# Q/K/V projection pipeline merged into one six-bank ring, with a staged start of the attention tanh and deferred BatchNorm statistics

A Trainium2 kernel in raw Bass, reviewed for correctness before it was run.

## The reference

~~~python
import numpy as np
import jax
import jax.numpy as jnp
def _softmax(x, axis=-1):
    return jax.nn.softmax(x, axis=axis)
def _gelu(x):
    return jax.nn.gelu(x, approximate=True)
def _silu(x):
    return jax.nn.silu(x)
def _sigmoid(x):
    return jax.nn.sigmoid(x)
def _layernorm(x, axis=-1, eps=1e-05):
    m = jnp.mean(x, axis=axis, keepdims=True)
    v = jnp.var(x, axis=axis, keepdims=True)
    return (x - m) / jnp.sqrt(v + eps)
def _scatter_add(tgt, idx, src, axis=0):
    return tgt.at[idx].add(src)
def _segment_sum(src, seg, n):
    return jax.ops.segment_sum(src, seg, n)
kernel_name = 'mk_adj_preln_d2_adj_r2_8a24e9'
def setup_inputs(seed: int=0):
    np.random.seed(seed)
    _w = jnp.asarray
    def _rec_inputs():
        import jax
        import jax.numpy as jnp
        _gk = jax.random.key(seed)
        x = -0.0002928 + 1 * jax.random.normal(jax.random.fold_in(_gk, 1), (2048, 256), jnp.float32)
        _w = (1.0 + jnp.arange(2048, dtype=jnp.float32)) ** (-0.5)
        _w = _w / _w.mean()
        _pij = jnp.clip(0.00195312 * _w[:, None] * _w[None, :], 0.0, 1.0)
        _a = jax.random.uniform(jax.random.fold_in(_gk, 2), (2048, 2048)) < _pij
        _a = jnp.logical_or(_a, jnp.swapaxes(_a, -1, -2))
        _a = jnp.logical_or(_a, jnp.eye(2048, dtype=bool))
        _af = _a.astype(jnp.float32)
        _af = _af * jax.random.uniform(jax.random.fold_in(_gk, 3), (2048, 2048), jnp.float32, 0.05, 5.41998)
        adj = _af
        return (x, adj)
    x, adj = _rec_inputs()
    def _L0_gnn_setup():
        import jax, jax.numpy as jnp
        import numpy as np
        N = 4096
        D = 256
        key = jax.random.key(seed)
        ks = jax.random.split(key, 6)
        s = 1.0 / np.sqrt(D)
        return {'x': jax.random.normal(ks[0], (N, D), jnp.float32), 'spatial_encoding': jax.random.normal(ks[1], (N, N), jnp.float32), 'edge_encoding': jax.random.normal(ks[2], (N, N), jnp.float32), 'Wq': jax.random.normal(ks[3], (D, D), jnp.float32) * s, 'bq': jnp.zeros((D,), jnp.float32), 'Wk': jax.random.normal(ks[4], (D, D), jnp.float32) * s, 'bk': jnp.zeros((D,), jnp.float32), 'Wv': jax.random.normal(ks[5], (D, D), jnp.float32) * s, 'bv': jnp.zeros((D,), jnp.float32)}
    _L0_gnn_all = _L0_gnn_setup()
    _L0_gnn_in = {k: v for k, v in _L0_gnn_all.items() if k in ('Wq', 'bq', 'Wk', 'bk', 'Wv', 'bv')}
    del _L0_gnn_all
    def _L1_gnn_setup():
        import jax, jax.numpy as jnp
        import numpy as np
        N, F, H = (1536, 256, 4)
        D = F // H
        ALPHA = 0.5
        EPS = 1e-06
        def _batchnorm(x, gamma, beta):
            m = jnp.mean(x, axis=0)
            v = jnp.var(x, axis=0)
            return (x - m) * jax.lax.rsqrt(v + EPS) * gamma + beta
        def _masked_softmax(scores, mask):
            s = jnp.where(mask, scores, -jnp.inf)
            att = jax.nn.softmax(s, axis=-1)
            return jnp.where(mask, att, 0.0)
        def _mlp_block(x, Wm, bm, g, b):
            h = jax.nn.elu(x @ Wm.T + bm) + x
            return _batchnorm(h, g, b)
        key = jax.random.key(seed)
        ks = jax.random.split(key, 12)
        X = jax.random.normal(ks[0], (N, F), dtype=jnp.float32)
        eye = jnp.eye(N, dtype=jnp.float32)
        local = (jax.random.uniform(ks[1], (N, N)) < 32.0 / N).astype(jnp.float32)
        local = jnp.clip(local + eye, 0.0, 1.0)
        longr = (jax.random.uniform(ks[2], (N, N)) < 16.0 / N).astype(jnp.float32)
        longr = jnp.clip(longr + eye, 0.0, 1.0)
        W = jax.random.normal(ks[3], (H, D, D), dtype=jnp.float32) * 0.1
        V = jax.random.normal(ks[4], (H, 2, D, 1), dtype=jnp.float32) * 0.1
        return {'X': X, 'local_pattern': local, 'long_range_pattern': longr, 'W': W, 'V': V, 'enc_bn_gamma': jnp.ones((F,), jnp.float32), 'enc_bn_beta': jnp.zeros((F,), jnp.float32), 'enc_mlp_W': jax.random.normal(ks[5], (F, F), dtype=jnp.float32) * 0.02, 'enc_mlp_b': jnp.zeros((F,), jnp.float32), 'enc_mlp_bn_gamma': jnp.ones((F,), jnp.float32), 'enc_mlp_bn_beta': jnp.zeros((F,), jnp.float32), 'dec_mlp_W': jax.random.normal(ks[6], (F, F), dtype=jnp.float32) * 0.02, 'dec_mlp_b': jnp.zeros((F,), jnp.float32), 'dec_mlp_bn_gamma': jnp.ones((F,), jnp.float32), 'dec_mlp_bn_beta': jnp.zeros((F,), jnp.float32)}
    _L1_gnn_all = _L1_gnn_setup()
    _L1_gnn_in = {k: v for k, v in _L1_gnn_all.items() if k in ('W', 'V', 'enc_bn_gamma', 'enc_bn_beta', 'enc_mlp_W', 'enc_mlp_b', 'enc_mlp_bn_gamma', 'enc_mlp_bn_beta', 'dec_mlp_W', 'dec_mlp_b', 'dec_mlp_bn_gamma', 'dec_mlp_bn_beta')}
    del _L1_gnn_all
    return {'x': x, 'adj': adj, 'L0_gnn_Wq': _L0_gnn_in['Wq'], 'L0_gnn_bq': _L0_gnn_in['bq'], 'L0_gnn_Wk': _L0_gnn_in['Wk'], 'L0_gnn_bk': _L0_gnn_in['bk'], 'L0_gnn_Wv': _L0_gnn_in['Wv'], 'L0_gnn_bv': _L0_gnn_in['bv'], 'L1_gnn_W': _L1_gnn_in['W'], 'L1_gnn_V': _L1_gnn_in['V'], 'L1_gnn_enc_bn_gamma': _L1_gnn_in['enc_bn_gamma'], 'L1_gnn_enc_bn_beta': _L1_gnn_in['enc_bn_beta'], 'L1_gnn_enc_mlp_W': _L1_gnn_in['enc_mlp_W'], 'L1_gnn_enc_mlp_b': _L1_gnn_in['enc_mlp_b'], 'L1_gnn_enc_mlp_bn_gamma': _L1_gnn_in['enc_mlp_bn_gamma'], 'L1_gnn_enc_mlp_bn_beta': _L1_gnn_in['enc_mlp_bn_beta'], 'L1_gnn_dec_mlp_W': _L1_gnn_in['dec_mlp_W'], 'L1_gnn_dec_mlp_b': _L1_gnn_in['dec_mlp_b'], 'L1_gnn_dec_mlp_bn_gamma': _L1_gnn_in['dec_mlp_bn_gamma'], 'L1_gnn_dec_mlp_bn_beta': _L1_gnn_in['dec_mlp_bn_beta']}
def reference(x, adj, L0_gnn_Wq, L0_gnn_bq, L0_gnn_Wk, L0_gnn_bk, L0_gnn_Wv, L0_gnn_bv, L1_gnn_W, L1_gnn_V, L1_gnn_enc_bn_gamma, L1_gnn_enc_bn_beta, L1_gnn_enc_mlp_W, L1_gnn_enc_mlp_b, L1_gnn_enc_mlp_bn_gamma, L1_gnn_enc_mlp_bn_beta, L1_gnn_dec_mlp_W, L1_gnn_dec_mlp_b, L1_gnn_dec_mlp_bn_gamma, L1_gnn_dec_mlp_bn_beta):
    import jax
    import jax.numpy as jnp
    def _L0_gnn_ref(x, spatial_encoding, edge_encoding, Wq, bq, Wk, bk, Wv, bv):
        import jax, jax.numpy as jnp
        import numpy as np
        N = 4096
        D = 256
        q = x @ Wq.T + bq
        k = x @ Wk.T + bk
        v = x @ Wv.T + bv
        scale = 1.0 / jnp.sqrt(jnp.asarray(q.shape[-1], q.dtype))
        a = q @ k.T * scale + spatial_encoding + edge_encoding
        attn = jax.nn.softmax(a, axis=-1)
        return attn @ v
    def _L1_gnn_ref(X, local_pattern, long_range_pattern, W, V, enc_bn_gamma, enc_bn_beta, enc_mlp_W, enc_mlp_b, enc_mlp_bn_gamma, enc_mlp_bn_beta, dec_mlp_W, dec_mlp_b, dec_mlp_bn_gamma, dec_mlp_bn_beta):
        import jax, jax.numpy as jnp
        import numpy as np
        N, F, H = (1536, 256, 4)
        D = F // H
        ALPHA = 0.5
        EPS = 1e-06
        def _batchnorm(x, gamma, beta):
            m = jnp.mean(x, axis=0)
            v = jnp.var(x, axis=0)
            return (x - m) * jax.lax.rsqrt(v + EPS) * gamma + beta
        def _masked_softmax(scores, mask):
            s = jnp.where(mask, scores, -jnp.inf)
            att = jax.nn.softmax(s, axis=-1)
            return jnp.where(mask, att, 0.0)
        def _mlp_block(x, Wm, bm, g, b):
            h = jax.nn.elu(x @ Wm.T + bm) + x
            return _batchnorm(h, g, b)
        n = X.shape[0]
        Xh = X.reshape(n, H, D).transpose(1, 0, 2)
        Xw = jnp.einsum('hnd,hde->hne', Xh, W)
        f1 = jnp.einsum('hnd,hd->hn', Xw, V[:, 0, :, 0])
        f2 = jnp.einsum('hnd,hd->hn', Xw, V[:, 1, :, 0])
        sig = jax.nn.sigmoid(f1[:, :, None] + f2[:, None, :])
        lmask = (local_pattern != 0)[None]
        gmask = (long_range_pattern != 0)[None]
        local_att = _masked_softmax(local_pattern[None] * sig, lmask)
        long_att = _masked_softmax(long_range_pattern[None] * sig, gmask)
        att = ALPHA * long_att + (1.0 - ALPHA) * local_att
        Xa = jnp.einsum('hij,hjd->hid', att, Xw)
        Xc = Xa.transpose(1, 0, 2).reshape(n, F)
        Xn = _batchnorm(Xc, enc_bn_gamma, enc_bn_beta)
        emb = _mlp_block(Xn, enc_mlp_W, enc_mlp_b, enc_mlp_bn_gamma, enc_mlp_bn_beta)
        Yh = emb.reshape(n, H, D).transpose(1, 0, 2)
        Y = jnp.einsum('hij,hjd->hid', att, Yh)
        Y = jnp.einsum('hnd,hed->hne', Y, W)
        Yc = Y.transpose(1, 0, 2).reshape(n, F)
        Yc = jax.nn.elu(Yc)
        out = _mlp_block(Yc, dec_mlp_W, dec_mlp_b, dec_mlp_bn_gamma, dec_mlp_bn_beta)
        return out
    h = jnp.maximum(_layernorm(x, axis=-1), 0.0)
    x = x + _L0_gnn_ref(h, adj, adj, L0_gnn_Wq, L0_gnn_bq, L0_gnn_Wk, L0_gnn_bk, L0_gnn_Wv, L0_gnn_bv)
    h = jnp.maximum(_layernorm(x, axis=-1), 0.0)
    x = x + _L1_gnn_ref(h, adj, adj, L1_gnn_W, L1_gnn_V, L1_gnn_enc_bn_gamma, L1_gnn_enc_bn_beta, L1_gnn_enc_mlp_W, L1_gnn_enc_mlp_b, L1_gnn_enc_mlp_bn_gamma, L1_gnn_enc_mlp_bn_beta, L1_gnn_dec_mlp_W, L1_gnn_dec_mlp_b, L1_gnn_dec_mlp_bn_gamma, L1_gnn_dec_mlp_bn_beta)
    return x
_drawn_inputs = setup_inputs
def setup_inputs(seed=0):
    import zlib
    import numpy as np
    out = dict(_drawn_inputs(seed))
    spreads = {'L0_gnn_bq': (0.0, 0.644),
     'L0_gnn_bk': (0.0, 0.8),
     'L0_gnn_bv': (0.0, 0.1),
     'L1_gnn_enc_bn_gamma': (1.0, 0.2),
     'L1_gnn_enc_bn_beta': (0.0, 0.8),
     'L1_gnn_enc_mlp_b': (0.0, 0.8),
     'L1_gnn_enc_mlp_bn_gamma': (1.0, 0.2),
     'L1_gnn_enc_mlp_bn_beta': (0.0, 0.55),
     'L1_gnn_dec_mlp_b': (0.0, 0.8),
     'L1_gnn_dec_mlp_bn_gamma': (1.0, 0.2),
     'L1_gnn_dec_mlp_bn_beta': (0.0, 0.1)}
    factors = {}
    for name, (base, spread) in spreads.items():
        noise = np.random.default_rng([zlib.crc32(name.encode()), seed]).standard_normal(out[name].shape)
        drawn = base * np.exp(spread * noise) if base else spread * noise
        out[name] = jnp.asarray(drawn.astype(out[name].dtype))
    for name, factor in factors.items():
        out[name] = (out[name] * factor).astype(out[name].dtype)
    return out
~~~

## The kernel before

This version passed the check below.

Parts that the change does not touch are left out, as marked.

~~~python
from contextlib import ExitStack
import concourse.bass as bass
from concourse import mybir
ALU = mybir.AluOpType
ACT = mybir.ActivationFunctionType
AX_X = mybir.AxisListType.X
F32 = mybir.dt.float32
F32R = mybir.dt.float32r
P = 128
KIB = 1024
BIG = 1.0e36
ROW_FLOOR = -1.0e27
ABOVE_ONE = 1.0 + 2.0 ** -23
LN_EPS = 1e-5
BN_EPS = 1e-6
BQ, BK, ENC_G, ENC_B, EMLP_B, EMLP_G, EMLP_BETA, DMLP_B, DMLP_G, DMLP_BETA = range(10)
def build(nc, x, adj, wqT, wkT, wvT, bv, cols, w_head, w_headT, v_head, enc_wT, dec_wT, out):
    N, D = x.shape
    H, E, _ = w_head.shape
    T = N // P
    KC = D // P
    CH = 512
    NCH = N // CH
    TPC = CH // P
    assert E * H == D and KC == 2 and H == 4 and T == 16
    adjm_dram = nc.dram_tensor("adjm_dram", [N, N], F32)
    att_dram = nc.dram_tensor("att_dram", [T * H, P, N], F32)
    with ExitStack() as ctx:
        def small(name, shape, dt=F32):
            return ctx.enter_context(nc.sbuf_tensor(name, shape, dt))
        def sem(name):
            return ctx.enter_context(nc.semaphore(name))
# ... lines 33 to 106 left out
        bank0 = ctx.enter_context(nc.psum_tensor("bank0", [P, CH], F32))
        banks123 = ctx.enter_context(nc.psum_tensor("banks123", [P, 3, CH], F32))
        banks4567 = ctx.enter_context(nc.psum_tensor("banks4567", [P, 4, CH], F32))
# ... lines 110 to 115 left out
        const_ready = sem("const_ready")
        bq_ready = sem("bq_ready")
        zeroed = sem("zeroed")
        wv_done = sem("wv_done")
        wx_ready = sem("wx_ready")
        ln1_stats = sem("ln1_stats")
        ln1_mv = sem("ln1_mv")
        ln1_veps = sem("ln1_veps")
        ln1_rstd = sem("ln1_rstd")
        hn_all_ready = sem("hn_all_ready")
        hT_filled = sem("hT_filled")
        hT_headed = sem("hT_headed")
        hT_split = sem("hT_split")
        w_headed = sem("w_headed")
        w_split = sem("w_split")
        bv_added = sem("bv_added")
        qk_done = sem("qk_done")
        qk_headed = sem("qk_headed")
        qk_split = sem("qk_split")
        v_done = sem("v_done")
        v_headed = sem("v_headed")
        v_split = sem("v_split")
        qcur_ready = sem("qcur_ready")
        scores_ready = sem("scores_ready")
        scores_used = sem("scores_used")
        rmax_ready = sem("rmax_ready")
        negm_ready = sem("negm_ready")
        probs_ready = sem("probs_ready")
        probsT_filled = sem("probsT_filled")
        probsT_head = sem("probsT_head")
        probsT_rest = sem("probsT_rest")
        pv_group = sem("pv_group")
        mask_ready = sem("mask_ready")
        masked = sem("masked")
# ... lines 150 to 162 left out
        f2_filled = sem("f2_filled")
        f2_act = sem("f2_act")
        f2_dve = sem("f2_dve")
        adjm_in = [sem(f"adjm_in{b}") for b in range(2)]
        fcur_ready = sem("fcur_ready")
# ... lines 168 to 225 left out
        def wait_apart(eng, s, value):
            if isinstance(value, int):
                wait(eng, s, value)
            else:
                eng.wait_ge(s, value).then_inc(waits_apart[eng is nc.vector], 1)
        def tile_no(i, count=T):
            if isinstance(i, int):
                return i
            return nc.s_assert_within(i, 0, count - 1, skip_runtime_bounds_check_because="the loop's count is fixed")
        def tile_cols(i):
            return bass.ds(tile_no(i) * P, P)
        def tile_row(i):
            return bass.ds(tile_no(i), 1)
        def loads(i, b):
            return 8 * i + (8 if b else 16)
        F2_PARTS = [(h, g) for g in range(NCH) for h in range(H)]
        F2_ACT = [n for n in range(H * NCH) if n < 6 or n % 2 == 0]
        F2_DVE = [n for n in range(H * NCH) if n not in F2_ACT]
        F2_EARLY = H * (NCH - 1)
        N_QK = 2 * KC * NCH
        N_WEIGHT_DMAS = 3 + 1 + 1
        @block.sync
        def _(sp):
            for g in range(NCH):
                sp.dma_start(x_sb[:, TPC * g:TPC * (g + 1)],
                             x[g * CH:(g + 1) * CH, :].rearrange("(t p) d -> p t d", p=P)).then_inc(x_in[g], 16)
                if g == 0:
                    for n, w in enumerate((wqT, wkT, wvT)):
                        sp.dma_start(wqkv[:, n], w.rearrange("(c p) d -> p c d", p=P)).then_inc(weights_in, 16)
                    sp.dma_start(vec[:], cols).then_inc(weights_in, 16)
                    sp.dma_start(bvb[:], bv.partition_broadcast(P)).then_inc(weights_in, 16)
            for k in range(2):
# ... lines 258 to 317 left out
            for c in range(NCH):
                sp.wait_ge(o_ready, 2 * (c + 1))
                sp.dma_start(out[c * CH:(c + 1) * CH, :].rearrange("(t p) d -> p t d", p=P),
                             ob[:, TPC * c:TPC * (c + 1)]).then_inc(out_stored, 16)
            sp.wait_ge(out_stored, 16 * NCH)
        @block.gpsimd
        def _(pool):
# ... lines 325 to 332 left out
            for g in range(NCH):
                gs = slice(TPC * g, TPC * (g + 1))
                pool.wait_ge(ln1_veps, g + 1)
                pool.tensor_tensor(rstd1[:, gs], veps[:, gs], neg_half[:, gs], ALU.pow).then_inc(ln1_rstd, 1)
            pool.wait_ge(weights_in, 16 * N_WEIGHT_DMAS)
            for g in range(NCH):
                gs = slice(TPC * g, TPC * (g + 1))
                pool.wait_ge(hn_all_ready, TPC * (g + 1))
                pool.tensor_tensor(x_sb[:, gs], x_sb[:, gs], bvb[:].unsqueeze(1).broadcast_to([P, TPC, D]),
                                   ALU.add).then_inc(bv_added, 1)
            def copy_q(k, b):
                pool.tensor_copy(qcur[:, b], qhl[:, :, tile_cols(k)]).then_inc(qcur_ready, 1)
            pool.wait_ge(qk_split, N_QK)
            copy_q(0, 0)
            copy_q(1, 1)
            def rstd_row():
                pool.tensor_tensor(rstd2[:], veps2[:], neg_half[:, 0:1], ALU.pow).then_inc(ln2_rstd, 1)
            for k in range(2):
                pool.wait_ge(scores_ready, NCH * (k + 1))
                copy_q(k + 2, k)
            with pool.Fori(2, T - 2, 2) as k:
                for b in range(2):
                    pool.wait_ge(ln2_veps, k + b - 1)
                    rstd_row()
                    pool.wait_ge(scores_ready, NCH * (k + b + 1))
# ... lines 358 to 368 left out
            def sigmoid(i, h):
                wait_apart(pool, tanh_ready, H * i + h + 1)
                pool.tensor_scalar(eb[:, h], eb[:, h], ABOVE_ONE, 0.5, ALU.add, ALU.mult).then_inc(sig_ready, 1)
            def negate_max(i, b, h):
                wait_apart(pool, hmax_ready, H * i + h + 1)
                pool.tensor_scalar(hneg[:, b, h:h + 1], hmax[:, b, h:h + 1], -1.0, None, ALU.mult
                                   ).then_inc(hneg_ready, 1)
            def tile_d(i, b, first=False):
                for h in range(H):
# ... lines 378 to 380 left out
                    elif not first:
                        negate_max(i - 1, 1 - b, H - 1)
                    if h == 2 and not first:
                        spread_inverse(i - 1)
            tile_d(0, 0, first=True)
# ... lines 386 to 392 left out
                pool.wait_ge(bn_ve, n + 1)
                pool.tensor_tensor(bnrs[:], bnve[:], neg_half[:, 0:KC], ALU.pow).then_inc(bn_rs, 1)
        @block.scalar
        def _(act):
            act.wait_ge(weights_in, 16 * N_WEIGHT_DMAS)
            act.activation(bq_s[:], vec[:, BQ], ACT.Copy, scale=1.0 / 32).then_inc(bq_ready, 1)
            for which in range(3):
                act.activation(whl[:, which, 0:KC], wqkv[:, which], ACT.Copy,
                               scale=1.0 / 32 if which == 0 else 1.0).then_inc(w_headed, 1)
            def relu_head(g):
                for c in range(KC):
                    act.wait_ge(hT_filled, KC * g + c + 1)
                    wait(act, v_done, TPC * (g - 1))
                    act.activation(hT[:, g % 2, c], bank[4 + c][:], ACT.Relu).then_inc(hT_headed, 1)
            nqk = nv = 0
            relu_head(0)
            for g in range(NCH):
                if g + 1 < NCH:
                    relu_head(g + 1)
                for which in range(2):
                    for f in range(KC):
                        act.wait_ge(qk_done, nqk + 1)
                        if nqk == 0:
                            act.wait_ge(bq_ready, 1)
                        bias = bq_s[:, f:f + 1] if which == 0 else vec[:, BK, f:f + 1]
                        act.activation((qhl, khl)[which][:, f, g * CH:(g + 1) * CH], bank[nqk % 4][:],
                                       ACT.Identity, bias=bias).then_inc(qk_headed, 1)
                        nqk += 1
                for t in range(TPC):
                    act.wait_ge(v_done, nv + 1)
                    act.activation(vhl[:, nv, 0:D], bank[6 + nv % 2][:, 0:D], ACT.Copy).then_inc(v_headed, 1)
                    nv += 1
            def probs(k, b):
                act.wait_ge(negm_ready, k + 1)
                act.activation(sc[:, b], sc[:, b], ACT.Exp, bias=negm[:, b:b + 1],
                               accum_out=rsum[:, b:b + 1]).then_inc(probs_ready, 1)
            def head(k, g):
                act.wait_ge(probsT_filled, NCH * k + g + 1)
                wait(act, pv_group, NCH * (k - 1) + g + 1)
                act.activation(att_hl[:, 0, g * CH:(g + 1) * CH], bank[4 + g % 2][:], ACT.Copy
                               ).then_inc(probsT_head, 1)
            def relu_hnT(k):
                act.wait_ge(hnT_filled, k + 1)
                act.activation(h2T[:], bank[7][:, 0:D].rearrange("p (c n) -> p c n", c=KC), ACT.Relu
                               ).then_inc(h2T_ready, 1)
            def copy_xw(k):
                act.wait_ge(xw_done, k + 1)
                both = bank[7][:, 0:KC * (P + 4)].rearrange("p (c n) -> p c n", c=KC)
                act.activation(xw[:, tile_row(k)].rearrange("p o (c n) -> p (o c) n", c=KC),
                               both[:, :, 0:P], ACT.Copy).then_inc(xw_copied, 1)
                act.activation(fnat[:, tile_row(k)].rearrange("p o (c n) -> p (o c) n", c=KC),
                               both[:, :, P:P + 4], ACT.Copy).then_inc(xw_copied, 1)
            def tile_b(k, b, scores=True, transposed=True, norm=True):
                if norm:
# ... lines 447 to 460 left out
            def copy_f2(n):
                h, g = F2_PARTS[n]
                act.wait_ge(f2_filled, n + 1)
                act.activation(f2b[:, h, g * CH:(g + 1) * CH], bank[n % 4], ACT.Copy).then_inc(f2_act, 1)
            for n in F2_ACT[:6]:
                copy_f2(n)
            relu_hnT(T - 1)
            for n in F2_ACT[6:]:
                if n == F2_EARLY:
                    copy_xw(T - 1)
                copy_f2(n)
            def tanh(i, b, h):
                if h == 0:
                    act.wait_ge(fcur_ready, i + 1)
                wait(act, eT_filled, 2 * (H * (i - 1) + h + 1))
                act.activation(eb[:, h], f2b[:, h], ACT.Tanh, bias=fcur[:, b, h:h + 1], scale=0.5
                               ).then_inc(tanh_ready, 1)
            def exp(i, b, h):
                act.wait_ge(hneg_ready, H * i + h + 1)
                act.activation(eb[:, h], eb[:, h], ACT.Exp, bias=hneg[:, b, h:h + 1],
                               accum_out=hsum[:, b, h:h + 1]).then_inc(exp_ready, 1)
            def copy_eT(i, h):
                act.wait_ge(eT_filled, 2 * (H * i + h) + 1)
                wait(act, pair_done, KC * (i - 1) + h // 2 + 1)
                wait(act, att_out[h], 16 * i)
                act.activation(att[:, h, 0:CH], bank[0], ACT.Copy).then_inc(attA, 1)
            def tile_d(i, b, first=False, last=False):
                for h in range(H):
                    if h < 2:
                        tanh(i, b, h + 2)
                    elif not last:
                        tanh(i + 1, 1 - b, h - 2)
                    if h > 0:
                        copy_eT(i, h - 1)
                    elif not first:
                        copy_eT(i - 1, H - 1)
                    exp(i, b, h)
            act.wait_ge(f2_act, len(F2_ACT))
            act.wait_ge(f2_dve, len(F2_DVE))
            tanh(0, 0, 0)
            tanh(0, 0, 1)
            tile_d(0, 0, first=True)
            tile_d(1, 1)
            tile_d(2, 0)
            with act.Fori(3, T - 1, 2) as i:
                tile_d(i, 1)
                tile_d(i + 1, 0)
            tile_d(T - 1, 1, last=True)
            copy_eT(T - 1, H - 1)
            act.wait_ge(bn_b, 1)
            for c in range(NCH):
                act.activation(xc[:, 1, c * CH:(c + 1) * CH], xc[:, 1, c * CH:(c + 1) * CH], ACT.Identity,
                               bias=bnb[:, 1:2], scale=bna[:, 1:2]).then_inc(xn1_ready, 1)
            for n in range(KC * NCH):
                f = n % KC
                act.wait_ge(z_done, n + 1)
                wait(act, hb_ready, n - 1)
                act.activation(et[:, n % 2], bank[n % 4][:], ACT.Exp, bias=vec[:, EMLP_B, f:f + 1]
                               ).then_inc(z_exp, 1)
                act.activation(et[:, 2 + n % 2], bank[n % 4][:], ACT.Relu, bias=vec[:, EMLP_B, f:f + 1]
                               ).then_inc(z_relu, 1)
            act.wait_ge(bn_b, 2)
            for c in range(NCH):
                act.activation(hb[:, 1, c * CH:(c + 1) * CH], hb[:, 1, c * CH:(c + 1) * CH], ACT.Identity,
                               bias=bnb[:, 1:2], scale=bna[:, 1:2]).then_inc(hbn1_ready, 1)
            for n in range(1, T // 2, 2):
                act.wait_ge(embT_filled, n + 1)
                act.activation(emb[:, 2 * n:2 * n + 2], bank[n % 4][:].rearrange("p (t d) -> p t d", t=2),
                               ACT.Copy).then_inc(emb_act, 1)
            def elu_in(n):
                act.wait_ge(yw_done, n + 1)
                act.activation(e1[:], bank[2][:, 0:D].rearrange("p (c n) -> p c n", c=KC), ACT.Exp
                               ).then_inc(e1_ready, 1)
            def mlp_out(n):
                act.wait_ge(zd_done, n + 1)
                for f in range(KC):
                    act.activation(e2[:, f], bank[3][:, f * P:(f + 1) * P], ACT.Exp,
                                   bias=vec[:, DMLP_B, f:f + 1])
                    last = act.activation(r2[:, f], bank[3][:, f * P:(f + 1) * P], ACT.Relu,
                                          bias=vec[:, DMLP_B, f:f + 1])
                last.then_inc(zd_exp, 1)
            def step_f(n):
                wait(act, t1_ready, n - 1)
                elu_in(n - 1)
                wait(act, hd_ready, n - 1)
                mlp_out(n - 1)
            step_f(1)
            with act.Fori(2, T + 1) as n:
                step_f(n)
            act.wait_ge(bn_b, 3)
            for c in range(NCH):
                act.activation(hd[:, 1, c * CH:(c + 1) * CH], hd[:, 1, c * CH:(c + 1) * CH], ACT.Identity,
                               bias=bnb[:, 1:2], scale=bna[:, 1:2]).then_inc(hdn1_ready, 1)
        @block.tensor
        def _(pe):
            PRODUCTS = ((0, 0), (0, 1), (1, 0))
            nqk = nv = 0
            def transpose_h(g):
                for c in range(KC):
                    wait(pe, hT_split, KC * (g - 1) + c + 1)
                    pe.wait_ge(hn_all_ready, TPC * (g + 1))
                    for t in range(TPC):
                        last = pe.transpose(bank[4 + c][:, t * P:(t + 1) * P],
                                            hn_all[:, TPC * g + t, c * P:(c + 1) * P], ident[:])
                    last.then_inc(hT_filled, 1)
            pe.wait_ge(const_ready, 3)
            transpose_h(0)
            pe.wait_ge(w_split, 3)
            for g in range(NCH):
                if g + 1 < NCH:
                    transpose_h(g + 1)
                pe.wait_ge(hT_split, KC * (g + 1))
                for which in range(2):
                    for f in range(KC):
                        wait(pe, qk_split, nqk - 3)
                        for n, (a, z) in enumerate(PRODUCTS):
                            for c in range(KC):
                                last = pe.matmul(bank[nqk % 4][:], whl[:, which, KC * a + c, f * P:(f + 1) * P],
                                                 hT[:, g % 2, KC * z + c], start=(n == c == 0),
                                                 stop=(n == 2 and c == KC - 1))
                        last.then_inc(qk_done, 1)
                        nqk += 1
                for t in range(TPC):
                    wait(pe, v_split, nv - 1)
                    for n, (a, z) in enumerate(PRODUCTS):
                        for c in range(KC):
                            last = pe.matmul(bank[6 + nv % 2][:, 0:D],
                                             hT[:, g % 2, KC * a + c, t * P:(t + 1) * P],
                                             whl[:, 2, KC * z + c], start=(n == c == 0),
                                             stop=(n == 2 and c == KC - 1))
                    last.then_inc(v_done, 1)
                    nv += 1
            pe.wait_ge(heads_in, 16 * 3 * H)
            wait(pe, v_split, T)
            for c in range(KC):
                last = pe.matmul(bank[7][:, 4 * c:4 * c + 4], wTbd[:, c], vbd[:, c])
            last.then_inc(wv_done, 1)
            def scores(k, b):
                pe.wait_ge(qcur_ready, k + 1)
                for n in range(NCH):
                    wait(pe, scores_used, NCH * (k - 1) + n + 1)
                    for c in range(KC):
                        for a, z in ((0, 0), (0, KC), (KC, 0)):
                            last = pe.matmul(bank[n][:], qcur[:, b, a + c], khl[:, z + c, n * CH:(n + 1) * CH],
                                             start=(c == 0 and a == z), stop=(c == KC - 1 and a > 0))
                    last.then_inc(scores_ready, 1)
            def transpose_probs(k, b, g):
# ... lines 608 to 610 left out
                for t in range(TPC):
                    last = pe.transpose(bank[4 + g % 2][:, t * P:(t + 1) * P],
                                        sc[:, b, g * CH + t * P:g * CH + (t + 1) * P], ident[:])
                last.then_inc(probsT_filled, 1)
            def attend(k, g):
# ... lines 616 to 619 left out
                if g == NCH - 1:
                    jobs = jobs[:TPC - 1] + jobs[TPC:] + [jobs[TPC - 1]]
                for n, (part, t) in enumerate(jobs):
                    if n == 0:
                        pe.wait_ge(probsT_head, NCH * k + g + 1)
# ... lines 625 to 637 left out
            def project_w(k):
                if isinstance(k, int) and k == 0:
                    pe.wait_ge(wx_ready, 1)
                pe.wait_ge(h2T_ready, k + 1)
# ... lines 642 to 644 left out
            def tile_b(k, b, scored=True, attended=True, norm=True):
                if scored:
                    scores(k, b)
                if norm and scored:
                    transpose_hn(k - 2)
                if attended:
                    transpose_probs(k - 1, 1 - b, 0)
                    for g in range(NCH):
                        if g + 1 < NCH:
                            transpose_probs(k - 1, 1 - b, g + 1)
                        if g == 0 and not scored:
                            transpose_hn(k - 2)
                        attend(k - 1, g)
                if norm and not (scored or attended):
                    transpose_hn(k - 2)
                if norm:
                    project_w(k - 2)
            pe.wait_ge(qk_split, N_QK)
            pe.wait_ge(v_split, T)
            tile_b(0, 0, attended=False, norm=False)
            tile_b(1, 1, norm=False)
            tile_b(2, 0)
            tile_b(3, 1)
            with pe.Fori(4, T, 2) as k:
                tile_b(k, 0)
                tile_b(k + 1, 1)
            tile_b(T, 0, scored=False)
            def spread_f2(n):
                h, g = F2_PARTS[n]
                if n >= 4:
                    if n - 4 in F2_ACT:
                        pe.wait_ge(f2_act, F2_ACT.index(n - 4) + 1)
                    else:
                        pe.wait_ge(f2_dve, F2_DVE.index(n - 4) + 1)
                for t in range(TPC):
                    last = pe.transpose(bank[n % 4][:, t * P:(t + 1) * P],
# ... lines 681 to 689 left out
            project_w(T - 1)
            for n in range(10, F2_EARLY):
                spread_f2(n)
            pe.wait_ge(xw_copied, 2 * T)
# ... lines 694 to 728 left out
            def tile_d(i, b, first=False):
# ... lines 730 to 740 left out
                attend_pair(i, b, 0, 0)
            pe.wait_ge(f2_act, len(F2_ACT))
            pe.wait_ge(f2_dve, len(F2_DVE))
            tile_d(0, 0, first=True)
            tile_d(1, 1)
# ... lines 746 to 765 left out
            for n in range(T // 2):
# ... lines 767 to 776 left out
                last.then_inc(embT_filled, 1)
            def attend_emb(n, src, c):
                wait(pe, yt_ready, KC * (n - 1) + c + 1)
                for j in range(T):
# ... lines 781 to 828 left out
        def _(dve):
            def row_stats(g):
                gs = slice(TPC * g, TPC * (g + 1))
                dve.wait_ge(x_in[g], 16)
                for t in range(TPC * g, TPC * (g + 1)):
                    dve.bn_stats(bnst[:, 0, t], x_sb[:, t]).then_inc(ln1_stats, 1)
                for t in range(TPC * g, TPC * (g + 1)):
                    dve.wait_ge(ln1_stats, t + 1)
                    dve.bn_aggr(mv1[:, t], bnst[:, 0, t]).then_inc(ln1_mv, 1)
                dve.wait_ge(ln1_mv, TPC * (g + 1))
                dve.tensor_scalar(veps[:, gs], mv1[:, gs, 1], LN_EPS, None, ALU.add).then_inc(ln1_veps, 1)
            def normalise_rows(g):
                dve.wait_ge(ln1_rstd, g + 1)
                for t in range(TPC * g, TPC * (g + 1)):
                    dve.tensor_scalar(hn_all[:, t], x_sb[:, t], mv1[:, t, 0:1], rstd1[:, t:t + 1],
                                      ALU.subtract, ALU.mult).then_inc(hn_all_ready, 1)
            def relu_rest(g):
                for c in range(KC):
                    dve.wait_ge(hT_headed, KC * g + c + 1)
                    dve.scalar_tensor_tensor(hT[:, g % 2, KC + c], bank[4 + c][:], 0.0,
                                             hT[:, g % 2, c].bitcast(F32), ALU.max, ALU.subtract
                                             ).then_inc(hT_split, 1)
            row_stats(0)
            normalise_rows(0)
            for which in range(3):
                dve.wait_ge(w_headed, which + 1)
                dve.scalar_tensor_tensor(whl[:, which, KC:2 * KC], wqkv[:, which],
                                         1.0 / 32 if which == 0 else 1.0,
                                         whl[:, which, 0:KC].bitcast(F32), ALU.mult, ALU.subtract
                                         ).then_inc(w_split, 1)
            relu_rest(0)
            row_stats(1)
            normalise_rows(1)
            row_stats(2)
            row_stats(3)
            nqk = nv = 0
            for g in range(NCH):
                if g + 1 < NCH:
                    relu_rest(g + 1)
                for which in range(2):
                    for f in range(KC):
                        dve.wait_ge(qk_headed, nqk + 1)
                        dst, cs = (qhl, khl)[which], slice(g * CH, (g + 1) * CH)
                        bias = bq_s[:, f:f + 1] if which == 0 else vec[:, BK, f:f + 1]
                        dve.scalar_tensor_tensor(dst[:, KC + f, cs], bank[nqk % 4][:], bias,
                                                 dst[:, f, cs].bitcast(F32), ALU.add, ALU.subtract
                                                 ).then_inc(qk_split, 1)
                        nqk += 1
                    if which == 0 and g + 2 < NCH:
                        normalise_rows(g + 2)
                for t in range(TPC):
                    dve.wait_ge(v_headed, nv + 1)
                    dve.tensor_tensor(vhl[:, nv, D:2 * D], bank[6 + nv % 2][:, 0:D],
                                      vhl[:, nv, 0:D].bitcast(F32), ALU.subtract).then_inc(v_split, 1)
                    nv += 1
            dve.wait_ge(heads_in, 16 * 3 * H)
            dve.wait_ge(wv_done, 1)
            dve.tensor_copy(wx[:, :, P:P + 4], bank[7][:, 0:4 * KC].rearrange("p (c k) -> p c k", c=KC)
                            ).then_inc(wx_ready, 1)
            dve.wait_ge(bv_added, NCH)
            def score_rows(k, b, n):
                wait_apart(dve, scores_ready, NCH * k + n + 1)
                if n == 0:
                    wait_apart(dve, adj_in[b], loads(k, b))
                    wait_apart(dve, probsT_filled, NCH * (k - 1))
                cs = slice(n * CH, (n + 1) * CH)
                dve.tensor_tensor_reduce(sc[:, b, cs], bank[n][:], adjt[:, b, cs], 2.0, -3.0e38, ALU.add,
                                         ALU.max, cmax[:, b, n:n + 1]).then_inc(scores_used, 1)
            def row_max(k, b):
# ... lines 898 to 902 left out
            def rest(k, g):
                dve.wait_ge(probsT_head, NCH * k + g + 1)
                wait(dve, pv_group, NCH * (k - 1) + g + 1)
                cs = slice(g * CH, (g + 1) * CH)
                dve.tensor_tensor(att_hl[:, 1, cs], bank[4 + g % 2][:], att_hl[:, 0, cs].bitcast(F32),
                                  ALU.subtract).then_inc(probsT_rest, 1)
            def mask_zero(k, b):
                wait(dve, adjm_out[b], loads(k, b) - 16)
                dve.tensor_scalar(msk[:, b], adjt[:, b], 0.0, -BIG, ALU.is_equal, ALU.mult
                                  ).then_inc(mask_ready, 1)
            def mask_add(k, b):
                dve.wait_ge(mask_ready, k + 1)
                dve.tensor_tensor(msk[:, b], msk[:, b], adjt[:, b], ALU.add).then_inc(masked, 1)
            def residual(k, b):
                row = x_sb[:, tile_row(k)].rearrange("p o d -> p (o d)")
# ... lines 918 to 925 left out
                wait_apart(dve, x1_ready, k + 1)
                dve.bn_stats(stats1[:], row).then_inc(ln2_stats, 1)
                wait_apart(dve, ln2_stats, k + 1)
                dve.bn_aggr(mv2[:], stats1[:]).then_inc(ln2_mv, 1)
                dve.wait_ge(ln2_mv, k + 1)
                dve.tensor_scalar(veps2[:], mv2[:, 1:2], LN_EPS, None, ALU.add).then_inc(ln2_veps, 1)
            def normalise(k):
                dve.wait_ge(ln2_rstd, k + 1)
                wait(dve, hnT_filled, k)
                dve.tensor_scalar(hn[:], x_sb[:, tile_row(k)].rearrange("p o d -> p (o d)"), mv2[:, 0:1],
                                  rstd2[:], ALU.subtract, ALU.mult).then_inc(hn_ready, 1)
            def tile_b(k, b, scored=True, attended=True, norm=True):
                if norm:
# ... lines 939 to 966 left out
            for n in F2_DVE:
                h, g = F2_PARTS[n]
                dve.wait_ge(f2_filled, n + 1)
                dve.tensor_copy(f2b[:, h, g * CH:(g + 1) * CH], bank[n % 4]).then_inc(f2_dve, 1)
            def bias(i, b):
                wait(dve, tanh_ready, H * (i - 1))
                f1 = fnat[:, tile_row(i)].rearrange("p o (h k) -> p (o h) k", k=2)[:, :, 0]
# ... lines 974 to 1038 left out
            def bn_affine(n, parts, gamma, beta):
                for c in range(KC):
                    dve.bn_aggr(bnmv[:, c], bnst[:, c, 0:parts].rearrange("p t s -> p (t s)")
                                ).then_inc(bn_mv, 1)
                dve.wait_ge(bn_mv, KC * (n + 1))
                dve.tensor_scalar(bnve[:], bnmv[:, :, 1], BN_EPS, None, ALU.add).then_inc(bn_ve, 1)
                dve.wait_ge(bn_rs, n + 1)
                dve.tensor_tensor(bna[:], vec[:, gamma], bnrs[:], ALU.mult).then_inc(bn_a, 1)
                dve.wait_ge(bn_a, n + 1)
                dve.tensor_tensor(bnt[:], bnmv[:, :, 0], bna[:], ALU.mult).then_inc(bn_t, 1)
                dve.wait_ge(bn_t, n + 1)
                dve.tensor_tensor(bnb[:], vec[:, beta], bnt[:], ALU.subtract).then_inc(bn_b, 1)
                dve.wait_ge(bn_b, n + 1)
            def affine0(buf, done):
                for c in range(NCH):
                    cs = slice(c * CH, (c + 1) * CH)
                    dve.tensor_scalar(buf[:, 0, cs], buf[:, 0, cs], bna[:, 0:1], bnb[:, 0:1], ALU.mult,
                                      ALU.add).then_inc(done, 1)
            dve.wait_ge(xc_stats, KC * T)
            bn_affine(0, T, ENC_G, ENC_B)
            affine0(xc, xn0_ready)
            for n in range(KC * NCH):
                f, c = n % KC, n // KC
                cs = slice(c * CH, (c + 1) * CH)
                dve.wait_ge(z_exp, n + 1)
                if f == 0:
                    dve.wait_ge(xn0_ready, c + 1)
                else:
                    dve.wait_ge(xn1_ready, c + 1)
                dve.scalar_tensor_tensor(et[:, 4 + n % 2], et[:, n % 2], 1.0, xc[:, f, cs], ALU.min, ALU.add
                                         ).then_inc(z_t, 1)
                dve.wait_ge(z_relu, n + 1)
                dve.wait_ge(z_t, n + 1)
                dve.scalar_tensor_tensor(hb[:, f, cs], et[:, 2 + n % 2], -1.0, et[:, 4 + n % 2], ALU.add,
                                         ALU.add).then_inc(hb_ready, 1)
                dve.wait_ge(hb_ready, n + 1)
                dve.bn_stats(bnst[:, f, c], hb[:, f, cs]).then_inc(hb_stats, 1)
            dve.wait_ge(hb_stats, KC * NCH)
            bn_affine(1, NCH, EMLP_G, EMLP_BETA)
            affine0(hb, hbn0_ready)
            for n in range(0, T // 2, 2):
                dve.wait_ge(embT_filled, n + 1)
                dve.tensor_copy(emb[:, 2 * n:2 * n + 2], bank[n % 4][:].rearrange("p (t d) -> p t d", t=2)
                                ).then_inc(emb_dve, 1)
            def scale_y(n, tile, c):
                dve.wait_ge(y_done, KC * n + c + 1)
                wait(dve, yw_done, n)
                dve.tensor_tensor(yt[:, c], bank[c][:, 0:P], rb[:, c, tile_cols(tile)], ALU.mult
                                  ).then_inc(yt_ready, 1)
            def elu(n):
                dve.wait_ge(e1_ready, n + 1)
                dve.tensor_scalar(t1[:], e1[:], 1.0, -1.0, ALU.min, ALU.add).then_inc(t1_ready, 1)
                wait(dve, zd_done, n)
                dve.wait_ge(t1_ready, n + 1)
                dve.scalar_tensor_tensor(yc[:], bank[2][:, 0:D].rearrange("p (c n) -> p c n", c=KC), 0.0,
                                         t1[:], ALU.max, ALU.add).then_inc(yc_ready, 1)
            def mlp_out(n, tile):
                dve.wait_ge(zd_exp, n + 1)
                dve.scalar_tensor_tensor(t2[:], e2[:], 1.0, yc[:], ALU.min, ALU.add).then_inc(t2_ready, 1)
                dve.wait_ge(t2_ready, n + 1)
                dve.scalar_tensor_tensor(hd[:, :, tile_cols(tile)], r2[:], -1.0, t2[:], ALU.add, ALU.add
                                         ).then_inc(hd_ready, 1)
                dve.wait_ge(hd_ready, n + 1)
                for c in range(KC):
                    dve.bn_stats(bnst[:, c, tile_row(tile)].rearrange("p o s -> p (o s)"),
                                 hd[:, c, tile_cols(tile)]).then_inc(hd_stats, 1)
            scale_y(0, T - 1, 0)
# ... lines 1106 to 1122 left out
            for n in range(T // 2):
                dve.wait_ge(oT_filled, n + 1)
                dve.tensor_tensor(ob[:, 2 * n:2 * n + 2], bank[4 + n % 4][:].rearrange("p (t d) -> p t d", t=2),
                                  x_sb[:, 2 * n:2 * n + 2], ALU.add).then_inc(o_ready, 1)
def kernel(**inputs):
    import numpy as np
# ... lines 1129 to 1150 left out
    args = [nc.dram_tensor(k, v.shape, mybir.dt.from_np(v.dtype), kind="ExternalInput").ap()
            for k, v in arrays.items()]
    out = nc.dram_tensor("out", a["x"].shape, mybir.dt.from_np(a["x"].dtype), kind="ExternalOutput").ap()
# ... lines 1154 to 1157 left out
~~~

## The change

The Q, K and V projections become one sequence of 32 jobs (8 per 512-row group) that rotate over PSUM banks 0, 1, 2, 3, 6 and 7. One set of semaphores (`proj_done`, `proj_headed`, `proj_split`) replaces six, so TensorE can run further ahead of the head/rest evacuation. The transposes, ReLU splits and LayerNorm statistics of later groups are moved to points inside this sequence. In the second layer, the first tanh calls wait only for the f2 parts up to the last one of their own head. In the encoder MLP, each `bn_stats` runs one step late so that VectorE does not stall on its own last result.

~~~diff
--- before.py
+++ after.py
@@ -128,14 +128,11 @@
         hT_split = sem("hT_split")
         w_headed = sem("w_headed")
         w_split = sem("w_split")
         bv_added = sem("bv_added")
-        qk_done = sem("qk_done")
-        qk_headed = sem("qk_headed")
-        qk_split = sem("qk_split")
-        v_done = sem("v_done")
-        v_headed = sem("v_headed")
-        v_split = sem("v_split")
+        proj_done = sem("proj_done")
+        proj_headed = sem("proj_headed")
+        proj_split = sem("proj_split")
         qcur_ready = sem("qcur_ready")
         scores_ready = sem("scores_ready")
         scores_used = sem("scores_used")
         rmax_ready = sem("rmax_ready")
@@ -241,9 +238,11 @@
         F2_PARTS = [(h, g) for g in range(NCH) for h in range(H)]
         F2_ACT = [n for n in range(H * NCH) if n < 6 or n % 2 == 0]
         F2_DVE = [n for n in range(H * NCH) if n not in F2_ACT]
         F2_EARLY = H * (NCH - 1)
-        N_QK = 2 * KC * NCH
+        PROJ = [(which, f) for which in range(2) for f in range(KC)] + [(2, t) for t in range(TPC)]
+        NP = len(PROJ)
+        PROJ_BANKS = (0, 1, 2, 3, 6, 7)
         N_WEIGHT_DMAS = 3 + 1 + 1
         @block.sync
         def _(sp):
             for g in range(NCH):
@@ -341,9 +340,9 @@
                 pool.tensor_tensor(x_sb[:, gs], x_sb[:, gs], bvb[:].unsqueeze(1).broadcast_to([P, TPC, D]),
                                    ALU.add).then_inc(bv_added, 1)
             def copy_q(k, b):
                 pool.tensor_copy(qcur[:, b], qhl[:, :, tile_cols(k)]).then_inc(qcur_ready, 1)
-            pool.wait_ge(qk_split, N_QK)
+            pool.wait_ge(proj_split, NP * NCH - TPC)
             copy_q(0, 0)
             copy_q(1, 1)
             def rstd_row():
                 pool.tensor_tensor(rstd2[:], veps2[:], neg_half[:, 0:1], ALU.pow).then_inc(ln2_rstd, 1)
@@ -401,28 +400,25 @@
                                scale=1.0 / 32 if which == 0 else 1.0).then_inc(w_headed, 1)
             def relu_head(g):
                 for c in range(KC):
                     act.wait_ge(hT_filled, KC * g + c + 1)
-                    wait(act, v_done, TPC * (g - 1))
+                    wait(act, proj_done, NP * (g - 1))
                     act.activation(hT[:, g % 2, c], bank[4 + c][:], ACT.Relu).then_inc(hT_headed, 1)
-            nqk = nv = 0
+            def proj_head(m):
+                g, (which, f) = m // NP, PROJ[m % NP]
+                src = bank[PROJ_BANKS[m % 6]]
+                act.wait_ge(proj_done, m + 1)
+                if which < 2:
+                    act.activation((qhl, khl)[which][:, f, g * CH:(g + 1) * CH], src, ACT.Identity,
+                                   bias=(bq_s, vec[:, BK])[which][:, f:f + 1]).then_inc(proj_headed, 1)
+                else:
+                    act.activation(vhl[:, TPC * g + f, 0:D], src[:, 0:D], ACT.Copy).then_inc(proj_headed, 1)
             relu_head(0)
-            for g in range(NCH):
-                if g + 1 < NCH:
-                    relu_head(g + 1)
-                for which in range(2):
-                    for f in range(KC):
-                        act.wait_ge(qk_done, nqk + 1)
-                        if nqk == 0:
-                            act.wait_ge(bq_ready, 1)
-                        bias = bq_s[:, f:f + 1] if which == 0 else vec[:, BK, f:f + 1]
-                        act.activation((qhl, khl)[which][:, f, g * CH:(g + 1) * CH], bank[nqk % 4][:],
-                                       ACT.Identity, bias=bias).then_inc(qk_headed, 1)
-                        nqk += 1
-                for t in range(TPC):
-                    act.wait_ge(v_done, nv + 1)
-                    act.activation(vhl[:, nv, 0:D], bank[6 + nv % 2][:, 0:D], ACT.Copy).then_inc(v_headed, 1)
-                    nv += 1
+            act.wait_ge(bq_ready, 1)
+            for m in range(NP * NCH):
+                proj_head(m)
+                if m % NP == 2 * KC - 1 and m // NP + 1 < NCH:
+                    relu_head(m // NP + 1)
             def probs(k, b):
                 act.wait_ge(negm_ready, k + 1)
                 act.activation(sc[:, b], sc[:, b], ACT.Exp, bias=negm[:, b:b + 1],
                                accum_out=rsum[:, b:b + 1]).then_inc(probs_ready, 1)
@@ -494,12 +490,13 @@
                         copy_eT(i, h - 1)
                     elif not first:
                         copy_eT(i - 1, H - 1)
                     exp(i, b, h)
-            act.wait_ge(f2_act, len(F2_ACT))
-            act.wait_ge(f2_dve, len(F2_DVE))
-            tanh(0, 0, 0)
-            tanh(0, 0, 1)
+            for h in range(H):
+                act.wait_ge(f2_act, len([n for n in F2_ACT if n <= F2_EARLY + h]))
+                act.wait_ge(f2_dve, len([n for n in F2_DVE if n <= F2_EARLY + h]))
+                if h < 2:
+                    tanh(0, 0, h)
             tile_d(0, 0, first=True)
             tile_d(1, 1)
             tile_d(2, 0)
             with act.Fori(3, T - 1, 2) as i:
@@ -553,9 +550,8 @@
                                bias=bnb[:, 1:2], scale=bna[:, 1:2]).then_inc(hdn1_ready, 1)
         @block.tensor
         def _(pe):
             PRODUCTS = ((0, 0), (0, 1), (1, 0))
-            nqk = nv = 0
             def transpose_h(g):
                 for c in range(KC):
                     wait(pe, hT_split, KC * (g - 1) + c + 1)
                     pe.wait_ge(hn_all_ready, TPC * (g + 1))
@@ -565,34 +561,27 @@
                     last.then_inc(hT_filled, 1)
             pe.wait_ge(const_ready, 3)
             transpose_h(0)
             pe.wait_ge(w_split, 3)
-            for g in range(NCH):
-                if g + 1 < NCH:
+            for m in range(NP * NCH):
+                g, (which, f) = m // NP, PROJ[m % NP]
+                dst = bank[PROJ_BANKS[m % 6]]
+                if m % NP == 0:
+                    pe.wait_ge(hT_split, KC * (g + 1))
+                wait(pe, proj_split, m - 5)
+                for n, (a, z) in enumerate(PRODUCTS):
+                    for c in range(KC):
+                        if which < 2:
+                            w, h = whl[:, which, KC * a + c, f * P:(f + 1) * P], hT[:, g % 2, KC * z + c]
+                            last = pe.matmul(dst, w, h, start=(n == c == 0), stop=(n == 2 and c == KC - 1))
+                        else:
+                            h, w = hT[:, g % 2, KC * a + c, f * P:(f + 1) * P], whl[:, 2, KC * z + c]
+                            last = pe.matmul(dst[:, 0:D], h, w, start=(n == c == 0), stop=(n == 2 and c == KC - 1))
+                last.then_inc(proj_done, 1)
+                if m % NP == 2 * KC - 1 and g + 1 < NCH:
                     transpose_h(g + 1)
-                pe.wait_ge(hT_split, KC * (g + 1))
-                for which in range(2):
-                    for f in range(KC):
-                        wait(pe, qk_split, nqk - 3)
-                        for n, (a, z) in enumerate(PRODUCTS):
-                            for c in range(KC):
-                                last = pe.matmul(bank[nqk % 4][:], whl[:, which, KC * a + c, f * P:(f + 1) * P],
-                                                 hT[:, g % 2, KC * z + c], start=(n == c == 0),
-                                                 stop=(n == 2 and c == KC - 1))
-                        last.then_inc(qk_done, 1)
-                        nqk += 1
-                for t in range(TPC):
-                    wait(pe, v_split, nv - 1)
-                    for n, (a, z) in enumerate(PRODUCTS):
-                        for c in range(KC):
-                            last = pe.matmul(bank[6 + nv % 2][:, 0:D],
-                                             hT[:, g % 2, KC * a + c, t * P:(t + 1) * P],
-                                             whl[:, 2, KC * z + c], start=(n == c == 0),
-                                             stop=(n == 2 and c == KC - 1))
-                    last.then_inc(v_done, 1)
-                    nv += 1
             pe.wait_ge(heads_in, 16 * 3 * H)
-            wait(pe, v_split, T)
+            pe.wait_ge(proj_split, NP * NCH)
             for c in range(KC):
                 last = pe.matmul(bank[7][:, 4 * c:4 * c + 4], wTbd[:, c], vbd[:, c])
             last.then_inc(wv_done, 1)
             def scores(k, b):
@@ -658,10 +647,8 @@
                 if norm and not (scored or attended):
                     transpose_hn(k - 2)
                 if norm:
                     project_w(k - 2)
-            pe.wait_ge(qk_split, N_QK)
-            pe.wait_ge(v_split, T)
             tile_b(0, 0, attended=False, norm=False)
             tile_b(1, 1, norm=False)
             tile_b(2, 0)
             tile_b(3, 1)
@@ -847,8 +834,21 @@
                     dve.wait_ge(hT_headed, KC * g + c + 1)
                     dve.scalar_tensor_tensor(hT[:, g % 2, KC + c], bank[4 + c][:], 0.0,
                                              hT[:, g % 2, c].bitcast(F32), ALU.max, ALU.subtract
                                              ).then_inc(hT_split, 1)
+            def proj_rest(m):
+                g, (which, f) = m // NP, PROJ[m % NP]
+                src = bank[PROJ_BANKS[m % 6]]
+                dve.wait_ge(proj_headed, m + 1)
+                if which < 2:
+                    dst, cs = (qhl, khl)[which], slice(g * CH, (g + 1) * CH)
+                    dve.scalar_tensor_tensor(dst[:, KC + f, cs], src, (bq_s, vec[:, BK])[which][:, f:f + 1],
+                                             dst[:, f, cs].bitcast(F32), ALU.add, ALU.subtract
+                                             ).then_inc(proj_split, 1)
+                else:
+                    nv = TPC * g + f
+                    dve.tensor_tensor(vhl[:, nv, D:2 * D], src[:, 0:D], vhl[:, nv, 0:D].bitcast(F32),
+                                      ALU.subtract).then_inc(proj_split, 1)
             row_stats(0)
             normalise_rows(0)
             for which in range(3):
                 dve.wait_ge(w_headed, which + 1)
@@ -858,30 +858,17 @@
                                          ).then_inc(w_split, 1)
             relu_rest(0)
             row_stats(1)
             normalise_rows(1)
-            row_stats(2)
-            row_stats(3)
-            nqk = nv = 0
-            for g in range(NCH):
-                if g + 1 < NCH:
+            for m in range(NP * NCH):
+                g = m // NP
+                proj_rest(m)
+                if m % NP == 0 and g + 2 < NCH:
+                    row_stats(g + 2)
+                if m % NP == 2 * KC - 1 and g + 1 < NCH:
                     relu_rest(g + 1)
-                for which in range(2):
-                    for f in range(KC):
-                        dve.wait_ge(qk_headed, nqk + 1)
-                        dst, cs = (qhl, khl)[which], slice(g * CH, (g + 1) * CH)
-                        bias = bq_s[:, f:f + 1] if which == 0 else vec[:, BK, f:f + 1]
-                        dve.scalar_tensor_tensor(dst[:, KC + f, cs], bank[nqk % 4][:], bias,
-                                                 dst[:, f, cs].bitcast(F32), ALU.add, ALU.subtract
-                                                 ).then_inc(qk_split, 1)
-                        nqk += 1
-                    if which == 0 and g + 2 < NCH:
-                        normalise_rows(g + 2)
-                for t in range(TPC):
-                    dve.wait_ge(v_headed, nv + 1)
-                    dve.tensor_tensor(vhl[:, nv, D:2 * D], bank[6 + nv % 2][:, 0:D],
-                                      vhl[:, nv, 0:D].bitcast(F32), ALU.subtract).then_inc(v_split, 1)
-                    nv += 1
+                if m % NP == NP - 1 and g + 2 < NCH:
+                    normalise_rows(g + 2)
             dve.wait_ge(heads_in, 16 * 3 * H)
             dve.wait_ge(wv_done, 1)
             dve.tensor_copy(wx[:, :, P:P + 4], bank[7][:, 0:4 * KC].rearrange("p (c k) -> p c k", c=KC)
                             ).then_inc(wx_ready, 1)
@@ -1056,8 +1043,12 @@
                                       ALU.add).then_inc(done, 1)
             dve.wait_ge(xc_stats, KC * T)
             bn_affine(0, T, ENC_G, ENC_B)
             affine0(xc, xn0_ready)
+            def stats_hb(n):
+                f, c = n % KC, n // KC
+                dve.wait_ge(hb_ready, n + 1)
+                dve.bn_stats(bnst[:, f, c], hb[:, f, c * CH:(c + 1) * CH]).then_inc(hb_stats, 1)
             for n in range(KC * NCH):
                 f, c = n % KC, n // KC
                 cs = slice(c * CH, (c + 1) * CH)
                 dve.wait_ge(z_exp, n + 1)
@@ -1066,14 +1057,15 @@
                 else:
                     dve.wait_ge(xn1_ready, c + 1)
                 dve.scalar_tensor_tensor(et[:, 4 + n % 2], et[:, n % 2], 1.0, xc[:, f, cs], ALU.min, ALU.add
                                          ).then_inc(z_t, 1)
+                if n > 0:
+                    stats_hb(n - 1)
                 dve.wait_ge(z_relu, n + 1)
                 dve.wait_ge(z_t, n + 1)
                 dve.scalar_tensor_tensor(hb[:, f, cs], et[:, 2 + n % 2], -1.0, et[:, 4 + n % 2], ALU.add,
                                          ALU.add).then_inc(hb_ready, 1)
-                dve.wait_ge(hb_ready, n + 1)
-                dve.bn_stats(bnst[:, f, c], hb[:, f, cs]).then_inc(hb_stats, 1)
+            stats_hb(KC * NCH - 1)
             dve.wait_ge(hb_stats, KC * NCH)
             bn_affine(1, NCH, EMLP_G, EMLP_BETA)
             affine0(hb, hbn0_ready)
             for n in range(0, T // 2, 2):
~~~

## The check

The check is the build for the chip, then a run in the instruction-level simulator with its race detector on. The run must end, and the outputs must be finite and agree with the reference within bounds. The ways it can end:

A. it passes
B. a data race: two accesses to the same memory (SBUF, PSUM or DRAM) that nothing orders, a PSUM bank conflict among them
C. a semaphore race: a wait that different increments can meet, or an increment or clear that is not ordered with a wait and can change what the wait sees
D. deadlock or hang: instructions wait on each other for ever, whether the build finds the cycle, the simulator stops, or the run times out
E. NaN or inf turns up in an output or on the way
F. wrong values: finite, but they differ from the reference by more than the check allows
G. a read of memory that was never written or still holds another tile's data, or an access out of bounds
H. the build refuses the kernel: no space, an operand or instruction that the hardware rules do not allow, or a check of the builder such as low-precision accumulation
I. the chip stops the program with an error

## The review, before the run

**Projection banks.** Job m uses `bank[PROJ_BANKS[m % 6]]`. PE writes it, ACT reads it after `proj_done >= m+1`, and DVE reads it after `proj_headed >= m+1`. PE reuses the bank under `wait(pe, proj_split, m - 5)`. Job 6 waits for 1, which is job 0's split, and job 31 waits for 26, which is job 25's. The DVE split follows the ACT head, so both readers are covered. Banks 4 and 5 stay with the transposes, guarded by `hT_split` at `KC*(g-1)+c+1`.

**hT, two slots.** `relu_head(g)` overwrites slot g%2 under `wait(act, proj_done, NP * (g - 1))`, so all 8 jobs of group g-2 are done. ACT calls it after job 8(g-1)+3, when that count has already passed. `relu_rest(g)` follows through `hT_headed`. PE waits `hT_split >= KC*(g+1)` at each group's first job.

**Deadlock.** After job 8g+3, PE runs `transpose_h(g+1)`, which needs `hn_all_ready >= 4(g+2)`.
- `normalise_rows(1)` precedes the DVE loop. `normalise_rows(2)` and `(3)` follow jobs 7 and 15, before PE needs them at jobs 11 and 19.
- They need `ln1_rstd` 3 and 4 from Pool, fed by `row_stats(2)` and `(3)` after jobs 0 and 8. Pool takes the groups in order.
- DVE reaches `relu_rest(g+1)` after job 8g+3, ACT reaches `relu_head(g+1)` after the same job, and PE has the transposes at that same point. PE's next jobs need splits no later than 8g+3, so there is no cycle.

**After the projections.** Each of the three semaphores ends at 32, with one incrementing engine each. Pool waits `NP * NCH - TPC` = 28. Jobs 24 to 27 are the last Q/K, so `copy_q` sees a complete `qhl`. PE waits `proj_split >= 32` before the `wTbd` matmul. That covers bank 7 (last used by job 29), the first `scores` writes to banks 0-3, and reads of `khl` and `vhl`, so the two removed waits were redundant.

**Operands.** Q/K has `whl` stationary and `hT` moving; V has the reverse, with PRODUCTS indices matching the old code. `bank[n % 4]` without `[:]` already occurs in `copy_f2` and in DVE's F2_DVE loop, so the bare element is accepted by ACT and DVE. `vec[:, BK][:, f:f+1]` is the old slice in two steps. ACT waits `bq_ready` before its first job; DVE inherits that through `proj_headed`.

**Early tanh.** F2_ACT is 0-6, 8, 10, 12, 14 (11 parts); F2_DVE is 7, 9, 11, 13, 15 (5 parts). The waits are (10,3), (10,4), (11,4), (11,5). Head 0 needs n = 0, 4, 8, 12, all within the first 10 ACT copies. Head 1 needs 1, 5, 9, 13, the last being the fourth DVE copy. `tile_d` begins only after all parts. The first tanh also waits `fcur_ready`. That appears to come from DVE's `bias`, defined after the F2_DVE loop, so writes to `eb` are no earlier relative to DVE or PE than before. PE still waits for all parts before reusing banks.

**Deferred statistics.** `stats_hb(n-1)` waits `hb_ready >= n`. Writing `et[:, 4 + n % 2]` at step n needs the hb operation n-2 finished; `stats_hb(n-2)` in step n-1 waited for exactly that. There are 7 calls in the loop plus one after it, giving the 8 that `hb_stats` expects. `f` and `c` inside the helper are local.

**Numerics and bounds.** The arithmetic and accumulation order per result are unchanged. The V row index is `TPC * g + f`, at most 15.

**Least trusted.** SBUF allocation and the SP waits are not shown, so a shared region could depend on the old order. In the new order `hT_filled`, `hT_split` and `hn_all_ready` only arrive later relative to the jobs, and DVE still enters the score phase through `wv_done`, so no weakened edge is found.

Chances: A 90%, B 4%, C 1%, D 2%, E 0.5%, F 1%, G 0.5%, H 1%, I 0%.
Forecast: A.

## The result

The version passed the check.

## Why

The run passed. The ordering below is read from the code.

**Six-bank ring.** Job m uses `bank[PROJ_BANKS[m % 6]]`, last used by job m-6. PE waits `wait(pe, proj_split, m - 5)`. DVE raises `proj_split` once per job in order, so the count m-5 means that job m-6 has been split. DVE splits only after `dve.wait_ge(proj_headed, m + 1)`, so ACT's read is covered too. With `m - 6`, PE could write a bank that DVE still reads. Banks 4 and 5 are outside `PROJ_BANKS` and stay with the `hT` transposes.

**The two `hT` slots.** Group g overwrites the slot of group g-2. `wait(act, proj_done, NP * (g - 1))` counts all eight jobs of every group up to g-2. `relu_rest` follows through `hT_headed`, and PE reads after `hT_split >= KC*(g+1)`. A factor of `TPC`, as in the old `v_done` wait, would count too few jobs of the merged sequence. The call's place after job 8(g-1)+3 would still have protected the slot, since ACT has by then waited for that job.

**Progress.** On DVE, `relu_rest(g+1)` comes after job 8g+3. It needs ACT's `relu_head(g+1)`, which needs PE's transposes, which need `hn_all_ready` at 4(g+2).
- Group 1 is normalised before the DVE loop. Groups 2 and 3 are normalised after jobs 7 and 15, before PE's transposes after jobs 11 and 19.
- Had `normalise_rows(g+1)` stood after `relu_rest(g+1)` in DVE's stream, the earlier instruction would have waited through ACT and PE for the later one, a deadlock (not run).
- Pool finishes all four `rstd1` groups before its `bvb` additions. That needs `row_stats(3)`, which does not wait for those additions.

**`x_sb` in place.** Pool adds `bvb` to a group only after `hn_all_ready >= TPC*(g+1)`, so the late `row_stats` and `normalise_rows` of that group have already read it.

**Hand-over.** PE waits `proj_split >= 32` before the `wTbd` matmul in bank 7, whose last projection job is 29. The same wait precedes every `scores` call, so the two removed waits were covered. Pool's 28 covers jobs 24 to 27, the last Q/K jobs.

**Staged tanh.** The waits are (10, 3), (10, 4), (11, 4) and (11, 5) on (`f2_act`, `f2_dve`). Head h needs parts h, h+4, h+8 and h+12, and both engines copy in list order. With `n < F2_EARLY + h`, the waits would not have covered the last part: for head 0, part 12 is ACT's tenth copy, and for head 1, part 13 is DVE's fourth.

**Deferred statistics.** `et[:, 4 + n % 2]` was last read by hb operation n-2. `stats_hb(n-2)`, called in step n-1, waits `hb_ready >= n-1`, which is that operation. Seven calls in the loop and one after it make the eight that `hb_stats` awaits. Without the last call, DVE would wait for an eighth increment that no printed instruction makes (not run).

**Not settled.** The definition of `bank`, the SBUF layout and the write of `fcur` stand in lines left out. The pass covers them, but the printed code does not explain them. Nothing shown says whether the reordering saves time.

## On a chip

No chip run is shown. The Trainium skill's PSUM page says that two engines on one bank and quadrant at once raise an error and can corrupt data. In the code printed, each reuse of a projection bank is ordered by a semaphore raised by the engine instruction itself, but the definition of `bank` is in lines left out, and neither real timing nor fp32r rounding on silicon is settled by the simulator.

## The review in hindsight

The forecast was right. The deciding step was to turn the ring's wait into job numbers at both ends: job 6 waits for job 0's split and job 31 for job 25's. The review then placed the moved calls in job order on PE, ACT, DVE and Pool: normalisation after jobs 7 and 15 against transposes after jobs 11 and 19. That closed the most likely hang.

It also recounted the f2 prefixes and found the `stats_hb` call that still protects the two `et` slots.

One gap was real though harmless: the review never followed `x_sb`, which Pool changes in place while DVE's statistics of later groups have moved into the job loop. The line `pool.wait_ge(hn_all_ready, TPC * (g + 1))` closes it. The reservation about unprinted lines was fair.

## What to carry to other kernels

When several counters are merged into one job sequence, work each wait out in job numbers: a ring of six banks needs the split of job m-6, which is a count of m-5. When calls move inside such a sequence, write the order on every engine side by side and check that each producer stands before the wait that needs it, including producers on a third engine. When a consumer is deferred by one step, find which wait now protects the double buffer, and count the extra call after the loop.
